# A change to a kernel

A Trainium2 kernel in raw Bass. Each change is traced through the code before it is run; then its result is given, and at the end why.

## The kernel

This version passes the check below. Parts that the changes do not touch are left out, as marked.

~~~python
from contextlib import ExitStack
import numpy as np
import concourse.bass as bass
from concourse import mybir
F32 = mybir.dt.float32
I32 = mybir.dt.int32
U32 = mybir.dt.uint32
BF16 = mybir.dt.bfloat16
F16 = mybir.dt.float16
ALU = mybir.AluOpType
ACT = mybir.ActivationFunctionType
AX_X = mybir.AxisListType.X
P = 128
B, S, D = 4, 256, 256
CTX = 128
T = B * S
TILES = T // P
KD = D // P
HALF = T // 2
PAIR = 1024
NORMS = 12
EPS = 1e-5
TWO_PI = 2.0 * np.pi
SIN_SCALE = float(np.float32(TWO_PI * (1 - 2e-7)))
ROUND = 1.5 * 2.0 ** 23
N_STATE, D_CONV, DT_RANK = 16, 4, 8
X_DBL = DT_RANK + 2 * N_STATE
MX_BLOCK, FP8_MAX = 32, 448.0
STAGE_SEMS = 64
class Order:
    def __init__(self, sem):
        self.sem, self.made, self.turn = sem, 0, None
    def mark(self, ins):
        self.made += 1
        ins.then_inc(self.sem, 1)
    def wait(self, eng):
        eng.wait_ge(self.sem, self.made if self.turn is None else self.turn + self.made)
    def link(self, eng, ins):
        self.mark(ins)
        self.wait(eng)
class Machine:
    def __init__(self, nc, ctx, dram):
# ... lines 43 to 46 left out
        self.hT = self.sb("hT", [P, KD, T])
# ... lines 48 to 57 left out
        self.h_ready = self.sem("h_ready")
# ... lines 59 to 62 left out
        self.pool_order = Order(self.sem("pool_order"))
        self.norm = -1
    def sb(self, name, shape, dt=F32):
        return self.ctx.enter_context(self.nc.sbuf_tensor(name, shape, dt))
    def sem(self, name):
        if self.stage_sems is None:
            return self.ctx.enter_context(self.nc.semaphore(name))
        self.stage_sems += 1
        assert self.stage_sems <= STAGE_SEMS
        return self.ctx.enter_context(self.nc.semaphore(name, num=self.first_stage_sem + self.stage_sems - 1))
    def pair(self, i, rows=P):
        return self.psum[0:rows, i * PAIR:(i + 1) * PAIR]
# ... lines 75 to 80 left out
    def weight_scope(self, last_stage):
        self.ctx = ExitStack()
        self.w_scope.append((last_stage, self.ctx))
    def drop_weights(self, stage):
        while self.w_scope and self.w_scope[-1][0] <= stage:
            self.w_scope.pop()[1].close()
    def load_weights(self, eng, groups):
        for group in groups:
            for name in self.w_loaded[group][2]:
# ... lines 90 to 96 stand in the diff
        for t in tiles:
            o.mark(nc.vector.bn_stats(m.stats[:, t, :], m.resid[:, t, :]))
        for t in tiles:
# ... lines 100 to 105 stand in the diff
        nc.vector.tensor_scalar(m.h[:, t, :], m.resid[:, t, :], m.moments[:, t, 0:1], m.rstd[:, 1, t:t + 1],
                                ALU.subtract, ALU.mult).then_inc(m.h_ready, 1)
def norm_gpsimd(m, pool, n):
    nc = m.nc
    for half in range(2):
        tiles = slice(half * TILES // 2, (half + 1) * TILES // 2)
        pool.wait_ge(m.moments_ready, 2 * n + half + 1)
        m.pool_order.link(pool, nc.gpsimd.tensor_scalar(m.rstd[:, 0, tiles], m.moments[:, tiles, 1], EPS, None, ALU.add))
        nc.gpsimd.tensor_tensor(m.rstd[:, 1, tiles], m.rstd[:, 0, tiles], m.minus_half[:, tiles], ALU.pow).then_inc(
            m.rstd_ready, 1)
def norm_tensor(m, pe, n):
    nc = m.nc
    for t in range(TILES):
        pe.wait_ge(m.h_ready, TILES * n + t + 1)
        for k in range(KD):
            at = k * PAIR + t * P
            ins = nc.tensor.transpose(m.psum[:, at:at + P], m.h[:, t, k * P:(k + 1) * P], m.ident[:])
        if t % 4 == 3:
            ins.then_inc(m.turned, 1)
def norm_scalar(m, act, j):
    nc = m.nc
    for half in range(2):
        act.wait_ge(m.turned, 2 * j + half + 1)
        for k in range(KD):
            cols = slice(half * HALF, (half + 1) * HALF)
            nc.scalar.activation(m.hT[:, k, cols], m.pair(k)[:, cols], ACT.Copy).then_inc(m.hT_ready, 1)
def wait_hT(m, eng, j, half=1):
    eng.wait_ge(m.hT_ready, 4 * j + 2 * (half + 1))
class Jobs:
    def __init__(self, m, label, first, jobs):
        self.m, self.first = m, first
# ... lines 137 to 139 left out
        self.emptied = {k: m.sem(label + "_emptied_" + k) for k in sorted(set(self.takers))}
    def at(self, name):
        return self.names.index(name)
    def pair(self, name, rows=P):
        return self.m.pair((self.first + self.at(name)) % 4, rows)
    def wait_room(self, eng, name):
        i = self.at(name) - 4
        if i >= 0:
            k = self.takers[i]
            eng.wait_ge(self.emptied[k], self.takers[:i + 1].count(k))
    def wait_filled(self, eng, name):
        eng.wait_ge(self.filled, self.at(name) + 1)
    def empty(self, name):
        return self.emptied[self.takers[self.at(name)]]
def project(m, pe, jobs, name, w, rhs, chunks, rows=P, turn=None):
    nc = m.nc
    jobs.wait_room(pe, name)
    out = jobs.pair(name, rows)
    for half in range(2):
        cols = slice(half * HALF, (half + 1) * HALF)
        if turn is not None:
            wait_hT(m, pe, turn, half)
        for k in range(chunks):
            ins = nc.tensor.matmul(out[:, cols], lhsT=w(k), rhs=rhs(k, cols), start=(k == 0), stop=(k == chunks - 1))
    ins.then_inc(jobs.filled, 1)
# ... lines 165 to 175 left out
def add_tokens(m, dve, jobs, names, scale=1.0, bias=None):
# ... lines 177 to 180 left out
    for q, name in enumerate(names):
        jobs.wait_filled(dve, name)
        r = m.resid[:, 4 * q:4 * q + 4, :]
        ps = jobs.pair(name).rearrange("p (t d) -> p t d", d=D)
        nc.vector.scalar_tensor_tensor(out=r, in0=ps, scalar=scale, in1=r, op0=ALU.mult,
                                       op1=ALU.add).then_inc(jobs.empty(name), 1)
def wcols(w, c):
    return lambda k: w[:, k, c * P:(c + 1) * P]
def feature_rhs(x):
    return lambda k, cols: x[:, k, cols]
def linear_attention(m, n, j):
    nc = m.nc
    w = m.w["l0_qkv"]
    jobs = Jobs(m, "l0a", 2, [(x + str(c), "vector" if x == "v" else "scalar") for c in range(KD) for x in "qkv"]
                + [("out0", "vector"), ("out1", "vector")])
# ... lines 196 to 201 left out
    with nc.Block(name="l0_attn") as block:
# ... lines 203 to 209 left out
        def _(pe):
# ... lines 211 to 213 left out
            for c in range(KD):
                for i, x in enumerate("qkv"):
                    project(m, pe, jobs, x + str(c), wcols(w, KD * i + c), feature_rhs(m.hT), KD,
                            turn=j if c + i == 0 else None)
# ... lines 218 to 221 left out
        def _(act):
            norm_scalar(m, act, j)
            for c in range(KD):
                for i, x in enumerate("qk"):
# ... lines 226 to 230 left out
                    nc.scalar.activation(r[i][:], jobs.pair(name), ACT.Relu).then_inc(jobs.empty(name), 1)
        @block.vector
        def _(dve):
# ... lines 234 to 236 left out
            for c in range(KD):
                dve.wait_ge(jobs.emptied["scalar"], 2 * c + 2)
# ... lines 239 to 241 left out
                o.wait(dve)
# ... lines 243 to 245 left out
                ins.then_inc(jobs.empty(name), 1)
                dve.wait_ge(jobs.empty(name), c + 1)
                o.mark(nc.vector.tensor_tensor_scan(sums[0][:], m.w["carry"][:], r[1][:], 0.0, ALU.mult, ALU.add))
                o.mark(nc.vector.tensor_tensor_scan(sums[1][:], m.w["carry"][:], e[1][:], 0.0, ALU.mult, ALU.add))
                o.wait(dve)
                for i in range(2):
                    o.mark(nc.vector.tensor_tensor(sums[i][:], e[0][:], sums[i][:], ALU.mult))
                o.wait(dve)
# ... lines 254 to 257 left out
def state_space(m, layer, n):
# ... lines 259 to 276 left out
    SLOTS = 4
    bc = [m.sb(g + f"bc{i}", [P, 2, T]) for i in range(SLOTS)]
    scratch = nc.dram_tensor(g + "scratch", (X_DBL, T), F32).ap()
# ... lines 280 to 287 left out
    GROUPS = N_STATE // SLOTS
    with nc.Block(name=g + "block") as block:
        @block.sync
        def _(sp):
# ... lines 292 to 294 left out
            rows = scratch[DT_RANK:X_DBL, :].rearrange("(a n) t -> n a t", n=N_STATE)
            for s in range(SLOTS):
                sp.dma_start(bc[s][:], rows[s].partition_broadcast(P)).then_inc(bc_in[s], 16)
# ... lines 298 to 303 left out
        def _(pool):
# ... lines 305 to 312 left out
            o.wait(pool)
            for c in range(KD):
                first = delta[:, c, :].rearrange("p (b s) -> p b s", s=S)[:, :, 0:1]
# ... lines 316 to 327 left out
        def _(pe):
            m.wait_weights(pe, g)
            for c in range(KD):
                for half in range(2):
                    cols = slice(half * HALF, (half + 1) * HALF)
# ... lines 333 to 336 left out
            for half in range(2):
                cols = slice(half * HALF, (half + 1) * HALF)
# ... lines 339 to 343 left out
            for c in range(KD):
                for half in range(2):
                    cols = slice(half * HALF, (half + 1) * HALF)
# ... lines 347 to 350 left out
            def add(c, rhs, start, stop):
                for half in range(2):
                    cols = slice(half * HALF, (half + 1) * HALF)
# ... lines 354 to 367 left out
            for q in range(2):
                for b in range(2 * q, 2 * q + 2):
                    for lh in range(2):
                        for c in range(KD):
                            at = q * PAIR + (2 * (b % 2) + lh) * D + c * P
# ... lines 373 to 376 left out
        def _(act):
# ... lines 378 to 405 left out
            with act.Fori(0, GROUPS) as i:
                for s in range(SLOTS):
                    for c in range(KD):
                        act.wait_ge(read_ready, i * (SLOTS * KD) + s * KD + c + 1)
                        at = i * SLOTS + s
# ... lines 411 to 463 left out
    def times(p, scalar, by, op0, op1, out=None):
        return ops.scalar_tensor_tensor(out=p if out is None else out, in0=p, scalar=scalar, in1=by, op0=op0, op1=op1)
# ... lines 466 to 470 left out
    times(p, 2.0, relu, ALU.mult, ALU.add, out=delta).then_inc(delta_ready, 1)
ROUTED_BY = 9
GROUP = 4
# ... lines 474 to 482 left out
def experts(m, n, j, tag, routed, top, rows, chunks, ahead, shared=0, normalize=False, floor=None):
# ... lines 484 to 489 left out
    BLOCKS = -(-((K * T + E * (P - 1)) // P) // GROUP) * GROUP
    GROUPS = BLOCKS // GROUP
    FEWEST = K * T // P // GROUP
    GONE = -2.0
    sb, sem = m.sb, lambda s: m.sem(tag + s)
# ... lines 495 to 502 left out
    before = sb(tag + "before", [P, TILES + 1, E])
# ... lines 504 to 510 left out
    turns = sb(tag + "turns", [P, GROUPS])
# ... lines 512 to 549 left out
    table = bank(4)[:, 0:BLOCKS]
# ... lines 551 to 559 left out
        sem(s) for s in ("logits", "less_max", "exps", "shared", "goes", "counted", "owner", "owners_filled",
                         "lists", "lanes", "tokens", "tabled", "table", "h_stored", "token", "x_turned",
                         "xT", "in_done", "silu", "gate", "g_turned", "gT", "down_done", "y", "filled",
                         "may_gather", "may_load", "accumulated", "latest", "latest_turned", "last"))
# ... lines 564 to 574 left out
    EARLIER = 16 if shared else 0
# ... lines 576 to 643 left out
    with nc.Block(name=tag + "block") as block:
        @block.sync
        def _(sp):
            for e in range(shared):
                at = shared_place(e)
# ... lines 649 to 677 left out
        def _(pool):
# ... lines 679 to 711 left out
            for c in range(K):
                if c < K - 1:
                    last = pool.value_load(last_block[0:1, c:c + 1], min_val=0, max_val=BLOCKS - 1)
# ... lines 715 to 725 left out
        def _(pe):
# ... lines 727 to 776 left out
            pe.wait_ge(table_ready, 1)
            def step(base, s, first, last):
                turn = lambda d: base * (16 // GROUP) + ((s - d) // GROUP + 1) * 16 + (EARLIER if d else 0)
                if not last:
                    pe.wait_ge(x_loaded[s % GROUP], turn(0))
                    if not first or s >= 2:
                        pe.wait_ge(xT_ready, base + (s - 1))
# ... lines 784 to 786 left out
                if (not first or s >= 1) and (not last or s < 1):
                    d = s - 1
                    pe.wait_ge(xT_ready, base + (d + 1))
                    pe.wait_ge(in_loaded[d % GROUP], turn(1))
                    if not first or d >= 2:
                        pe.wait_ge(gate_done, base + (d - 1))
# ... lines 793 to 796 left out
                if (not first or s >= 2) and (not last or s < 2):
                    d = s - 2
                    pe.wait_ge(gate_done, base + (d + 1))
                    if not first or d >= 2:
                        pe.wait_ge(gT_ready, base + (d - 1))
# ... lines 802 to 805 left out
                if not first or s >= 3:
                    d = s - 3
                    pe.wait_ge(gT_ready, base + (d + 1))
                    pe.wait_ge(down_loaded[d % GROUP], turn(3))
                    if not first or d >= 2:
                        pe.wait_ge(y_ready, base + d)
# ... lines 812 to 817 left out
        def _(act):
# ... lines 819 to 829 left out
            def step(base, s, first, last):
                if not last:
                    act.wait_ge(x_turned, base + (s + 1))
                    if not first or s >= 2:
                        act.wait_ge(in_done, base + (s - 1))
                    nc.scalar.activation(xT[s % 2][:], xT_ps[s % 2], ACT.Copy).then_inc(xT_ready, 1)
                if (not first or s >= 1) and (not last or s < 1):
                    d = s - 1
                    act.wait_ge(in_done, base + (d + 1))
                    if not first or d >= 2:
                        act.wait_ge(gate_done, base + (d - 1))
                    nc.scalar.activation(silu[d % 2][:], in_ps[d % 2][:, 0:F], ACT.Silu).then_inc(silu_done, 1)
                if not first:
                    d = s - 4
                    act.wait_ge(y_ready, base + (d + 2))
# ... lines 845 to 848 left out
        def _(dve):
            o = m.dve_order
            def pick(src, dst):
                for c in range(K):
                    o.mark(nc.vector.scalar_tensor_tensor(out=picked[c % 2][:], in0=number[:], scalar=float(c + 1),
                                                          in1=src[:], op0=ALU.is_equal, op1=ALU.mult))
                    if c:
                        dve.wait_ge(o.sem, o.made - 1)
                        o.mark(nc.vector.tensor_reduce(dst[:, c - 1, :], picked[(c - 1) % 2][:], AX_X, ALU.add))
                        o.wait(dve)
                o.wait(dve)
# ... lines 860 to 873 left out
            nc.vector.tensor_tensor(probs[:, :, 0:routed], logits[:, :, 0:routed],
                                    row[:].unsqueeze(2).to_broadcast([P, TILES, routed]), ALU.subtract).then_inc(less_max, 1)
# ... lines 876 to 882 left out
            o.wait(dve)
# ... lines 884 to 887 left out
            o.wait(dve)
# ... lines 889 to 926 left out
            for c in range(K):
# ... lines 928 to 933 left out
                dve.wait_ge(o.sem, o.made)
# ... lines 935 to 938 left out
            nc.vector.tensor_copy(token_of[:, 0:BLOCKS], table).then_inc(table_ready, 1)
# ... lines 940 to 945 left out
            def step(base, s, first, last):
                if (not first or s >= 2) and (not last or s < 2):
                    d = s - 2
                    dve.wait_ge(g_turned, base + (d + 1))
                    if not first or d >= 2:
                        dve.wait_ge(down_done, base + (d - 1))
                    nc.vector.tensor_copy(gatedT[d % 2][:], gT_ps[d % 2]).then_inc(gT_ready, 1)
                if (not first or s >= 1) and (not last or s < 1):
                    d = s - 1
                    dve.wait_ge(silu_done, base + (d + 1))
                    if not first or d >= 2:
                        dve.wait_ge(g_turned, base + (d - 1))
                    nc.vector.tensor_tensor(gated[d % 2][:], silu[d % 2][:], in_ps[d % 2][:, F:2 * F],
                                            ALU.mult).then_inc(gate_done, 1)
                if not first or s >= 3:
                    d = s - 3
                    dve.wait_ge(down_done, base + (d + 1))
                    if not first:
                        dve.wait_ge(y_stored[d % GROUP], base * (16 // GROUP) + (d // GROUP + 1) * 16)
# ... lines 965 to 982 left out
def rotate(m, dve, jobs, name, swapped, cos, sin, tmp, out, bias=(None, None)):
    nc, o = m.nc, m.dve_order
    for x, table, t, b in ((name, cos, tmp[0], bias[0]), (swapped, sin, tmp[1], bias[1])):
        jobs.wait_filled(dve, x)
        src = jobs.pair(x).rearrange("p (b s) -> p b s", s=S)
        if b is None:
            ins = nc.vector.tensor_tensor(t, src, table, ALU.mult)
        else:
            ins = nc.vector.scalar_tensor_tensor(out=t, in0=src, scalar=b, in1=table, op0=ALU.add, op1=ALU.mult)
        ins.then_inc(jobs.empty(x), 1)
        dve.wait_ge(jobs.empty(x), jobs.takers[:jobs.at(x) + 1].count("vector"))
    o.link(dve, nc.vector.tensor_tensor(out, tmp[0], tmp[1], ALU.add))
class Attention:
    LAG = 16
    BLOCK = 8
    QUAD = 4
    Q_PARTS = (0, 0, 1, 0, 2, 1)
    K_PARTS = (0, 1, 0, 2, 0, 1)
    SPANS = ((0, 1), (1, 2), (2, 4))
# ... lines 1002 to 1007 stand in the diff
        self.rows = len(self.Q_PARTS) * self.hd
        self.sides = 2 if self.rows + 3 <= 64 else 1
        self.tiles = heads // self.sides
        self.per = self.BLOCK // self.sides
        self.stride = self.hd + 1
        self.width = heads * self.stride
        self.keys = 384 if causal else 512
        self.maxima = 3 if causal else 2
        sb, sem = m.sb, lambda s: m.sem(tag + s)
        self.work = sb(tag + "work", [P, 4 * T])
        self.rotated, self.residue = ([self.work[:, (2 * k + i) * T:(2 * k + i + 1) * T] for i in range(2)] for k in range(2))
        self.tmp = [m.h[:, 4 * i:4 * i + 4, :].rearrange("p t d -> p (t d)") for i in range(2)]
        self.prob = [self.work[:, i * 512:(i + 1) * 512] for i in range(8)]
        mixed = sb(tag + "mixed", [P, 2, S])
        self.mixed = [mixed[:, i, :] for i in range(2)] + [m.hT[:, c, (B - 1) * S:] for c in range(KD)]
        self.parts = [sb(tag + f"parts{i}", [P, 3, T], BF16) for i in range(2 * KD)]
        self.packed = {x: sb(tag + f"{x}_packed", [P, self.tiles, T], BF16) for x in "qk"}
# ... lines 1025 to 1027 left out
        self.neg_parts = [sb(tag + f"neg_parts{i}", [P, 2, self.sides, 3, self.per], BF16) for i in range(2)]
        self.neg_rows = [sb(tag + f"neg_rows{i}", [3 * self.BLOCK, S], BF16) for i in range(2)]
        self.inv = sb(tag + "inv", [P, 2, self.BLOCK])
        self.out = m.h
        self.ident = sb(tag + "ident", [P, P], BF16)
        if causal:
            self.after = sb(tag + "after", [P, P], BF16)
        (self.rot_ready, self.high, self.residue_ready, self.middle, self.split, self.ones_ready, self.v_ones,
         self.v_ready, self.ident_ready, self.turn_filled, self.turn_emptied, self.neg_ready, self.scored, self.exp_done,
         self.mixed_filled, self.mixed_ready, self.inv_ready,
         self.whole_ready) = (
# ... lines 1039 to 1045 stand in the diff
        n, blocks = self.n, self.n // self.BLOCK
        found = []
        if s < n:
            found.append(("max", s))
        if s % 8 == 3 and 0 <= (s - 11) // 8 < blocks:
            found.append(("neg", (s - 11) // 8))
        if s % 8 == 6 and 0 <= (s - 30) // 8 < blocks:
            found.append(("out", (s - 30) // 8))
        per_batch = self.heads // self.BLOCK
# ... lines 1055 to 1061 left out
    def head(self, i):
        b, i = divmod(i, self.heads)
        if self.sides == 2:
            c, hh = i % 2, i // 2
            return b, 64 * c, hh, c * self.hpc + hh
        return b, 0, i, i
    def split_scalar(self, act, i, scale):
        x, parts = self.rotated[i % 2], self.parts[i]
        act.wait_ge(self.rot_ready, i + 1)
        self.m.nc.scalar.activation(parts[:, 0, :], x, ACT.Copy, scale=scale).then_inc(self.high, 1)
        act.wait_ge(self.residue_ready, i + 1)
        self.m.nc.scalar.activation(parts[:, 1, :], self.residue[i % 2], ACT.Copy).then_inc(self.middle, 1)
    def rest_vector(self, dve, i, scale):
        nc, x, parts = self.m.nc, self.rotated[i % 2], self.parts[i]
        dve.wait_ge(self.high, i + 1)
        if i >= 2:
# ... lines 1078 to 1110 stand in the diff
            parts, neg = self.neg_parts[k % 2], self.neg[k % 2]
            if self.causal:
                pool.wait_ge(self.whole_ready, k + 1)
            else:
                pool.wait_ge(self.turn_emptied, self.slot("max", k * self.BLOCK + self.BLOCK - 1) + 1)
            if k >= 2:
                pool.wait_ge(self.turn_filled, self.slot("neg", k - 2) + 1)
            x = neg[:, 0:2, :].rearrange("p q (h c) -> p q c h", c=self.sides)
            rest = self.neg_rest[:].rearrange("p q (c h) -> p q c h", c=self.sides)
            o.link(pool, nc.gpsimd.tensor_copy(parts[:, :, :, 0, :], x))
            o.link(pool, nc.gpsimd.tensor_tensor(rest, x, parts[:, :, :, 0, :], ALU.subtract))
            o.link(pool, nc.gpsimd.tensor_copy(parts[:, :, :, 1, :], rest))
            nc.gpsimd.tensor_tensor(parts[:, :, :, 2, :], rest, parts[:, :, :, 1, :], ALU.subtract).then_inc(self.neg_ready, 1)
            pool.wait_ge(self.neg_ready, k + 1)
            b, _, tile, _ = self.head(k * self.BLOCK)
            pool.wait_ge(self.turn_emptied, self.slot("neg", k) + 1)
            for c in range(self.sides):
                rows = self.neg_rows[k % 2][c * 3 * self.per:(c + 1) * 3 * self.per, :]
                dst = self.packed["q"][64 * c + self.rows:64 * c + self.rows + 3, tile:tile + self.per, b * S:(b + 1) * S]
                pool.dma_start(dst, rows).then_inc(self.neg_loaded[k % 2], 16)
    def tensor(self, pe, before_last):
        nc, m, n = self.m.nc, self.m, self.n
        step = self.sides
        def room(kind, i):
            at = self.slot(kind, i)
            if at >= 3:
# ... lines 1137 to 1144 stand in the diff
            out = room("max", i)
            q, k = (self.packed[x][base:base + self.rows, tile, b * S:(b + 1) * S] for x in "qk")
            if not self.causal:
                for qt in range(2):
                    ins = nc.tensor.matmul(out[:, qt * S:(qt + 1) * S], lhsT=q[:, qt * P:(qt + 1) * P], rhs=k, start=True,
                                           stop=True)
            else:
                for qt in range(2):
                    for kt in range(qt + 1):
                        at = (qt + kt) * P
                        ins = nc.tensor.matmul(out[:, at:at + P], lhsT=q[:, qt * P:(qt + 1) * P], rhs=k[:, kt * P:(kt + 1) * P],
                                               start=True, stop=kt < qt)
                    ins = nc.tensor.matmul(out[:, at:at + P], lhsT=self.ident[:], rhs=self.after[:], start=False, stop=True)
            ins.then_inc(self.turn_filled, 1)
        def turned(i):
            b, base, tile, _ = self.head(i)
            block = i // self.BLOCK
            if i % self.BLOCK == 0:
                pe.wait_ge(self.neg_loaded[block % 2], 16 * self.sides * (block // 2 + 1))
# ... lines 1164 to 1166 left out
            q, k = (self.packed[x][base:base + self.rows + 3, tile, b * S:(b + 1) * S] for x in "qk")
            if not self.causal:
# ... lines 1169 to 1171 left out
            else:
                for kt in range(2):
                    cols = slice(kt * S, kt * S + (2 - kt) * P)
# ... lines 1175 to 1179 left out
        def mix(quad):
# ... lines 1181 to 1184 left out
            for j in range(self.QUAD):
                for kt in range(2):
# ... lines 1187 to 1189 left out
                    first = kt * P if self.causal else 0
# ... lines 1191 to 1202 left out
        def back(k):
            pe.wait_ge(self.mixed_ready, 2 * k + 2)
            out = room("out", k)
            for qt in range(2):
                for half in range(2):
                    at = qt * S + half * P
# ... lines 1209 to 1211 left out
        def features(b):
            pe.wait_ge(self.turn_emptied, self.slot("out", (b + 1) * self.heads // self.BLOCK - 1) + 1)
            out = room("outT", b)
            for c in range(KD):
                for qt in range(2):
                    at = c * S + qt * P
                    ins = nc.tensor.transpose(out[:, at:at + P], self.out[:, 2 * b + qt, c * P:(c + 1) * P], m.ident[:])
            ins.then_inc(self.turn_filled, 1)
        pe.wait_ge(self.ident_ready, 2 if self.causal else 1)
        pe.wait_ge(self.v_ready, 2)
        make = {"max": natural, "neg": negative, "out": back, "outT": features}
        last = n // self.BLOCK - 1
# ... lines 1224 to 1252 left out
    def vector(self, dve, before_last):
        nc, n, hd = self.m.nc, self.n, self.hd
        last = ("outT", B - 1)
        for s in range(n + 40):
            for kind, i in self.slots_of(s):
                if (kind, i) == last:
                    before_last()
                at = self.slot(kind, i)
                dve.wait_ge(self.turn_filled, at + 1)
# ... lines 1262 to 1269 left out
                elif kind == "neg":
                    if i >= 2:
                        dve.wait_ge(self.neg_loaded[i % 2], 16 * self.sides * (i // 2))
                    ins = nc.vector.tensor_copy(self.neg_rows[i % 2][:], bank[0:3 * self.BLOCK, 0:S])
                elif kind == "out":
# ... lines 1275 to 1277 left out
                    nc.vector.reciprocal(self.inv[:], src[:, :, :, hd]).then_inc(self.inv_ready, 1)
                    dve.wait_ge(self.inv_ready, i + 1)
                    b, h = divmod(i * self.BLOCK, self.heads)
                    dst = self.out[:, 2 * b:2 * b + 2, h * hd:(h + self.BLOCK) * hd].rearrange("p q (h d) -> p q h d", d=hd)
                    ins = nc.vector.tensor_tensor(dst, src[:, :, :, 0:hd],
                                                  self.inv[:].unsqueeze(3).to_broadcast([P, 2, self.BLOCK, hd]), ALU.mult)
                else:
                    dst = self.m.hT[:, :, i * S:(i + 1) * S]
                    ins = nc.vector.tensor_copy(dst, bank.rearrange("p (c s) -> p c s", c=KD))
                ins.then_inc(self.turn_emptied, 1)
                if kind == "max" and self.causal and i % self.BLOCK == self.BLOCK - 1:
                    dve.wait_ge(self.turn_emptied, at + 1)
                    nc.vector.tensor_tensor(self.neg[k % 2][:, 1, :], self.neg[k % 2][:, 1, :], self.neg[k % 2][:, 2, :],
                                            ALU.min).then_inc(self.whole_ready, 1)
def softmax_attention(m, n, j, tag, heads, causal):
    nc = m.nc
# ... lines 1294 to 1320 stand in the diff
                    m.wait_weights(pool, tag)
# ... lines 1322 to 1342 stand in the diff
            for k in sorted(jobs.emptied):
                pe.wait_ge(jobs.emptied[k], jobs.takers.count(k))
            def out(name, batches):
                pe.wait_ge(a.turn_emptied, a.slot("outT", batches - 1) + 1)
                project_tokens(m, pe, ends, (name,), lambda k, t: m.hT[:, k, (t + 4 * ends.at(name)) * P:][:, 0:P],
                               lambda k, t: w("o")[:, k, :], KD)
            def first_half():
                pe.wait_ge(a.exp_done, a.n)
                out("out0", 2)
            a.tensor(pe, first_half)
            pe.wait_ge(a.mixed_ready, a.n // a.QUAD)
# ... lines 1354 to 1364 stand in the diff
            for q in range(2):
                name = f"v{q}"
                jobs.wait_filled(act, name)
                src = jobs.pair(name).rearrange("p (t h d) -> p t h d", t=4, d=a.hd)
                dst = a.v[:, 4 * q:4 * q + 4, 0:a.width].rearrange("p t (h w) -> p t h w", w=a.stride)[:, :, :, 0:a.hd]
                nc.scalar.activation(dst, src, ACT.Copy).then_inc(jobs.empty(name), 1)
            act.wait_ge(jobs.emptied["scalar"], 2)
            act.sem_inc(a.v_ready, 2)
            a.scalar(act)
# ... lines 1374 to 1399 stand in the diff
            turn(1)
            for i in range(2, 2 * KD + 2):
                a.rest_vector(dve, i - 2, scales[i - 2])
# ... lines 1403 to 1411 stand in the diff
                r = m.resid[:, 4 * q:4 * q + 4, :]
                nc.vector.tensor_tensor(r, ends.pair(name).rearrange("p (t d) -> p t d", d=D), r,
                                        ALU.add).then_inc(ends.empty(name), 1)
            def add_first():
                if not self_attn:
                    dve.wait_ge(biased, 1)
                add("out0")
            a.vector(dve, add_first)
            add("out1")
def feature_attention(m, n, j):
# ... lines 1422 to 1424 left out
    HPC, HD = 8, 16
    chunks = [("q", 0), ("q", 1), ("k", 0)]
    jobs = Jobs(m, tag + "in", 2, [(f"{x}{c}{s}", "vector") for x, c in chunks for s in ("", "s")]
                + [("v", "vector"), ("norm", "scalar")] + [(f"p{x}{c}", "vector") for x, c in chunks]
                + [("t0", "scalar"), ("t1", "scalar"), ("out0", "vector"), ("out1", "vector")])
    tmp = [m.sb(tag + f"rot{i}", [P, B, S]) for i in range(2)]
    x = {f"{k}{c}": m.sb(tag + f"{k}{c}", [P, T]) for k, c in chunks}
    sq = {f"{k}{c}": m.sb(tag + f"sq_{k}{c}", [P, T]) for k, c in chunks}
    feats = {"q0": m.pair(1), "q1": sq["q1"][:], "k0": sq["k0"][:]}
    v = m.sb(tag + "v", [P, TILES, P])
    norm = m.sb(tag + "norm", [P, len(chunks), TILES, HPC])
    whole = m.sb(tag + "whole", [P, T])
# ... lines 1437 to 1440 left out
    (rotated, turns_ready, feats_ready, v_ready, pair_done, weight_done, value_done, att_done) = (
        m.sem(tag + s) for s in ("rotated", "turns", "feats", "v_ready", "pair", "weight", "value", "att"))
    def head_products(eng, ops, c, t, step, done):
# ... lines 1444 to 1448 left out
        else:
            g = weight[c].rearrange("p k q -> p q k").unsqueeze(2).to_broadcast([P, HPC, HD, HPC])
            vt = v[:, t, :].rearrange("p (k d) -> p d k", d=HD).unsqueeze(1).to_broadcast([P, HPC, HD, HPC])
            ops.tensor_tensor(value_prod[c][:], g, vt, ALU.mult).then_inc(done, 1)
# ... lines 1453 to 1455 left out
    scratch = nc.dram_tensor(tag + "scratch", (B, 2 * HPC, S, HD), F32).ap()
    with nc.Block(name=tag + "block") as block:
        @block.sync
        def _(sp):
# ... lines 1460 to 1463 left out
            rows = scratch.rearrange("b h (s r) d -> b (h s) (r d)", r=HD).rearrange("b (q p) f -> b p q f", p=P)
            for b in range(B):
                sp.wait_ge(stored[b], 32)
                sp.dma_start(m.h[:, 2 * b:2 * b + 2, :], rows[b]).then_inc(att_back, 16)
# ... lines 1468 to 1482 left out
        def _(pe):
            norm_tensor(m, pe, n)
            m.wait_weights(pe, tag)
            hT = feature_rhs(m.hT)
# ... lines 1487 to 1497 left out
            for i, (k, c) in enumerate(chunks):
                pe.wait_ge(rotated, i + 1)
                for t in range(TILES):
                    at = (i * TILES + t) * HPC
# ... lines 1502 to 1518 left out
            pe.wait_ge(jobs.emptied["scalar"], 3)
# ... lines 1520 to 1522 left out
        def _(act):
            norm_scalar(m, act, j)
            jobs.wait_filled(act, "norm")
            nc.scalar.activation(norm[:].rearrange("p a t h -> p (a t h)"),
                                 jobs.pair("norm")[:, 0:len(chunks) * TILES * HPC], ACT.Sqrt).then_inc(jobs.empty("norm"), 1)
            for i, (k, c) in enumerate(chunks):
                act.wait_ge(turns_ready, i + 1)
                nc.scalar.activation(feats[f"{k}{c}"], sq[f"{k}{c}"][:], ACT.Sin, scale=SIN_SCALE).then_inc(feats_ready, 1)
            for c in range(KD):
                jobs.wait_filled(act, f"t{c}")
                nc.scalar.activation(m.hT[:, c, :], jobs.pair(f"t{c}"), ACT.Copy, scale=2.0 / HD).then_inc(jobs.empty(f"t{c}"), 1)
        @block.vector
        def _(dve):
# ... lines 1536 to 1538 left out
            tables = [w(t)[:].unsqueeze(1).to_broadcast([P, B, S]) for t in ("cos", "sin")]
# ... lines 1540 to 1547 left out
            nc.vector.tensor_tensor(v[:], jobs.pair("v").rearrange("p (t d) -> p t d", d=P),
                                    w("v_b")[:].unsqueeze(1).to_broadcast([P, TILES, P]), ALU.add).then_inc(jobs.empty("v"), 1)
            dve.wait_ge(jobs.empty("v"), 2 * len(chunks) + 1)
            dve.sem_inc(v_ready, 1)
            dve.wait_ge(jobs.empty("norm"), 1)
# ... lines 1553 to 1556 left out
            for i, (k, c) in enumerate(chunks):
# ... lines 1558 to 1560 left out
                heads = lambda a: a.rearrange("p (x f) -> p x f", f=HD)
                r = norm[:, i, :, :].rearrange("p t h -> p (t h)").unsqueeze(2).to_broadcast([P, TILES * HPC, HD])
                nc.vector.tensor_tensor(heads(f), heads(jobs.pair(name)), r, ALU.mult).then_inc(jobs.empty(name), 1)
                dve.wait_ge(jobs.empty(name), jobs.takers[:jobs.at(name) + 1].count("vector"))
                o.link(dve, nc.vector.tensor_scalar(heads(f)[:, :, 8:16], heads(f)[:, :, 8:16], 0.25, None, ALU.add))
                o.link(dve, nc.vector.tensor_scalar(whole[:], f, ROUND, -ROUND, ALU.add, ALU.add))
                nc.vector.tensor_tensor(f, f, whole[:], ALU.subtract).then_inc(turns_ready, 1)
                dve.wait_ge(turns_ready, i + 1)
# ... lines 1569 to 1587 left out
def context_mixing(m, n, j):
# ... lines 1589 to 1591 left out
    jobs = Jobs(m, tag + "in", 2, [("q", "scalar"), ("k", "scalar"), ("e0", "scalar"), ("e1", "scalar"),
                                   ("t0", "scalar"), ("t1", "scalar"), ("out0", "vector"), ("out1", "vector")])
# ... lines 1594 to 1600 left out
    with nc.Block(name=tag + "block") as block:
# ... lines 1602 to 1605 left out
        def _(pe):
# ... lines 1607 to 1611 left out
            pe.wait_ge(jobs.emptied["scalar"], 2)
# ... lines 1613 to 1622 left out
            for half in range(2):
                name = f"t{half}"
                jobs.wait_room(pe, name)
                for b in range(2 * half, 2 * half + 2):
                    for nt in range(2):
                        for mt in range(2):
                            at = (b % 2 * 2 + nt) * S + mt * P
# ... lines 1630 to 1632 left out
            pe.wait_ge(jobs.emptied["scalar"], 6)
# ... lines 1634 to 1636 left out
        def _(act):
            norm_scalar(m, act, j)
            m.wait_weights(act, tag)
            for x, dst in (("q", q), ("k", k)):
                jobs.wait_filled(act, x)
                nc.scalar.activation(dst[:], jobs.pair(x), ACT.Identity, bias=w(x + "_b")[:, 0:1]).then_inc(jobs.empty(x), 1)
            for half in range(2):
# ... lines 1644 to 1648 left out
                ins.then_inc(jobs.empty(name), 1)
            for half in range(2):
                name = f"t{half}"
                jobs.wait_filled(act, name)
                nc.scalar.activation(attT[:, 4 * half:4 * half + 4, :].rearrange("p t s -> p (t s)"), jobs.pair(name),
                                     ACT.Copy).then_inc(jobs.empty(name), 1)
# ... lines 1655 to 1668 left out
def gated_recurrence(m, n, j):
# ... lines 1670 to 1673 left out
    jobs = Jobs(m, tag + "in", 2, [(f"{x}{c}", "scalar") for x in kinds for c in range(KD)]
                + [("out0", "vector"), ("out1", "vector")])
    val = {x: m.sb(tag + x, [P, KD, T]) for x in kinds}
    part = m.sb(tag + "part", [P, T])
    att = m.sb(tag + "att", [P, KD, T])
    bias_ready, att_ready = m.sem(tag + "bias"), m.sem(tag + "att")
    with nc.Block(name=tag + "block") as block:
# ... lines 1681 to 1686 left out
        def _(pe):
            norm_tensor(m, pe, n)
            m.wait_weights(pe, tag)
            for x in kinds:
                for c in range(KD):
                    project(m, pe, jobs, f"{x}{c}", wcols(w(x), c), feature_rhs(m.hT), KD,
                            turn=j if x == kinds[0] and c == 0 else None)
# ... lines 1694 to 1726 left out
def mx_round(m, eng, ops, o, x, work, scale, inv, scaled=True):
# ... lines 1728 to 1731 left out
    o.link(eng, nc.vector.tensor_reduce(scale, blocks(x), AX_X, ALU.max, apply_absolute_value=True))
# ... lines 1733 to 1738 left out
    ins = ops.tensor_tensor(x, x, work, ALU.subtract)
# ... lines 1740 to 1743 left out
def mx_feed_forward(m, n, j):
# ... lines 1745 to 1747 left out
    INNER = 1024
    KI = INNER // P
    natural = {x: m.sb(tag + "nat_" + x, [P, 2 * INNER]) for x in ("gate", "up", "down")}
    gateT, upT = (m.sb(tag + x + "T", [P, KD, INNER]) for x in ("gate", "up"))
    downT = m.sb(tag + "downT", [P, KI, D])
    work = m.sb(tag + "work", [P, 2 * INNER])
    scales = [m.sb(tag + f"scale{i}", [P, 2 * INNER // MX_BLOCK]) for i in range(2)]
# ... lines 1755 to 1765 left out
    with nc.Block(name=tag + "block") as block:
# ... lines 1767 to 1777 left out
        def _(pe):
            def turn_weight(i):
# ... lines 1780 to 1783 left out
                for k in range(2):
                    for f in range(KI):
                        if x == "down":
                            chunk, part = 4 * k + f // 2, f % 2
# ... lines 1788 to 1792 left out
            def up(t):
                if t:
                    pe.wait_ge(inner_done, t)
                for p, wt in enumerate((gateT, upT)):
                    for half in range(2):
                        if t and p and half:
                            turn(t - 1)
                        for k in range(KD):
                            cols = slice(half * 512, (half + 1) * 512)
# ... lines 1802 to 1804 left out
            def turn(t):
# ... lines 1806 to 1932 left out
def decoder(nc, dram, out):
    with ExitStack() as ctx:
# ... lines 1935 to 1965 left out
        first = nc.free_semaphores[0]
# ... lines 1967 to 1992 left out
def constants():
# ... lines 1994 to 2015 left out
    freq = 10000.0 ** -(np.arange(2) / 2)
    by_feature = f // 16
    axis, which = by_feature // 4, by_feature % 4 // 2
    turns = freq[which] / TWO_PI * np.where(by_feature % 2, 1, -1)
# ... lines 2020 to 2058 left out
        for part in range(2):
# ... lines 2060 to 2108 left out
~~~

## The check

Each version is built for the chip and then run in the instruction-level simulator with its race detector on. The run must end, and the outputs must be finite and agree with the reference within bounds. A version can fail by a data race, a semaphore race, a deadlock, NaN or inf, wrong values, a read of memory that it has not written, or a refusal by the build. The simulator fills memory that was never written with NaN and refuses most reads of bytes that still belong to an earlier tile. The race detector takes semaphore waits and drains, with what follows from them, as order. Queue order serves between TensorE's matmuls and transposes, except in the row-tile case below; on another engine it does not order a compute instruction's write after an earlier compute instruction's read, whatever the distance. It also counts as data races, when nothing orders them, two engines on one PSUM bank and 32-partition quadrant, reads included; two matmuls from different row tiles of one tiling mode into one bank and quadrant; and two Pool instructions in which different Q7 cores both read or both write the same 16 partitions, the cores being counted from each operand's start partition. A wait on an engine's compute instruction covers its earlier compute instructions. Most reads of SBUF or PSUM bytes last written under another tensor's name are refused, padding included.

## Change 1, to the kernel above

~~~diff
--- before.py
+++ after.py
@@ -90,7 +90,7 @@
                 eng.dma_start(self.w[name][:], self.dram[name]).then_inc(self.w_loaded[group][0], 16)
     def wait_weights(self, eng, group):
         eng.wait_ge(self.w_loaded[group][0], self.w_loaded[group][1])
-def norm_vector(m, dve, n):
+def norm_vector(m, dve, n, meanwhile=None):
     nc, o = m.nc, m.dve_order
     for half in range(2):
         tiles = range(half * TILES // 2, (half + 1) * TILES // 2)
@@ -100,6 +100,8 @@
             dve.wait_ge(o.sem, o.made - len(tiles) + 1 + t - tiles[0])
             ins = nc.vector.bn_aggr(m.moments[:, t, :], m.stats[:, t, :])
         ins.then_inc(m.moments_ready, 1)
+    if meanwhile is not None:
+        meanwhile()
     for t in range(TILES):
         if t % (TILES // 2) == 0:
             dve.wait_ge(m.rstd_ready, 2 * n + 1 + t // (TILES // 2))
@@ -1002,6 +1004,7 @@
     ONES = float(np.array([0x3F803F80], np.uint32).view(np.float32)[0])
     def __init__(self, m, tag, heads, causal):
         self.m, self.causal, self.heads = m, causal, heads
+        self.order = [(x, c) for c in range(KD) for x in range(2)] if causal else [(x, c) for x in (1, 0) for c in range(KD)]
         self.hpc = heads // KD
         self.hd = D // heads
         self.n = B * heads
@@ -1039,7 +1042,9 @@
             sem(s) for s in ("rot_ready", "high", "residue", "middle", "split", "ones", "v_ones", "v_ready", "ident",
                              "turn_filled", "turn_emptied", "neg_ready", "scored", "exp_done", "mixed_filled",
                              "mixed_ready", "inv_ready", "whole_ready"))
-        self.loaded = [sem(f"loaded{i}") for i in range(len(self.SPANS))]
+        self.last_split = sem("last_split")
+        self.first_loaded = [sem(f"first_loaded{c}") for c in range(KD)]
+        self.loaded = [None] + [sem(f"loaded{i}") for i in range(1, len(self.SPANS))]
         self.neg_loaded = m.neg_sems[tag]
         self.slots = [x for s in range(self.n + 40) for x in self.slots_of(s)]
     def slots_of(self, s):
@@ -1078,33 +1083,38 @@
             dve.wait_ge(self.split, i - 1)
         nc.vector.scalar_tensor_tensor(out=self.residue[i % 2], in0=x, scalar=scale, in1=parts[:, 0, :], op0=ALU.mult,
                                        op1=ALU.subtract).then_inc(self.residue_ready, 1)
-    def low_vector(self, dve, i):
+    def low(self, eng, ops, i, made):
         parts = self.parts[i]
-        dve.wait_ge(self.middle, i + 1)
-        self.m.nc.vector.tensor_tensor(parts[:, 2, :], self.residue[i % 2], parts[:, 1, :],
-                                       ALU.subtract).then_inc(self.split, 1)
-    def load(self, eng, i, c, x):
+        eng.wait_ge(self.middle, i + 1)
+        ops.tensor_tensor(parts[:, 2, :], self.residue[i % 2], parts[:, 1, :], ALU.subtract).then_inc(made, 1)
+    def load(self, eng, span, i, part):
+        x, c = self.order[i]
         base, tile = (64 * c, 0) if self.sides == 2 else (0, c * self.hpc)
-        cols = slice(self.SPANS[i][0] * S, self.SPANS[i][1] * S)
-        for r, part in enumerate((self.Q_PARTS, self.K_PARTS)[x]):
-            rows = slice(base + r * self.hd, base + (r + 1) * self.hd)
-            eng.dma_start(self.packed["qk"[x]][rows, tile:tile + self.hpc, cols], self.parts[2 * c + x][:, part, cols]).then_inc(
-                self.loaded[i], 16)
+        cols = slice(self.SPANS[span][0] * S, self.SPANS[span][1] * S)
+        for r, at in enumerate((self.Q_PARTS, self.K_PARTS)[x]):
+            if at == part:
+                rows = slice(base + r * self.hd, base + (r + 1) * self.hd)
+                loaded = self.loaded[span] if span else self.first_loaded[c]
+                eng.dma_start(self.packed["qk"[x]][rows, tile:tile + self.hpc, cols], self.parts[i][:, part, cols]).then_inc(
+                    loaded, 16)
     def sync(self, sp):
-        for i in range(len(self.SPANS)):
-            for c in range(KD):
-                for x in range(2):
-                    if i == 0:
-                        sp.wait_ge(self.split, KD * c + x + 1)
-                        if c == 0 and x == 1:
-                            sp.wait_ge(self.ones_ready, 1)
-                    self.load(sp, i, c, x)
-    def gpsimd_ones(self, pool):
-        nc = self.m.nc
+        for span in range(len(self.SPANS)):
+            for i, (x, c) in enumerate(self.order):
+                if span == 0 and x == 1:
+                    sp.wait_ge(self.ones_ready, 1)
+                last = i == 2 * KD - 1
+                made = ((self.high, i + 1), (self.middle, i + 1), (self.last_split, 1) if last else (self.split, i + 1))
+                for part in range(3):
+                    if span == 0:
+                        sp.wait_ge(*made[part])
+                    self.load(sp, span, i, part)
+    def gpsimd(self, pool, n, meanwhile):
+        nc, o = self.m.nc, self.m.pool_order
+        pool.wait_ge(self.m.h_ready, TILES * (n + 1))
+        nc.gpsimd.memset(self.packed["k"][:].bitcast(F32), self.ONES).then_inc(self.ones_ready, 1)
         nc.gpsimd.memset(self.v[:], 1.0).then_inc(self.v_ones, 1)
-    def gpsimd(self, pool, meanwhile):
-        nc, o = self.m.nc, self.m.pool_order
-        nc.gpsimd.memset(self.packed["k"][:].bitcast(F32), self.ONES).then_inc(self.ones_ready, 1)
+        for i in range(2 * KD - 1):
+            self.low(pool, nc.gpsimd, i, self.split)
         for k in range(self.n // self.BLOCK):
             if k == 2:
                 meanwhile()
@@ -1137,8 +1147,12 @@
                 pe.wait_ge(self.turn_emptied, at - 2)
             return self.bank(at % 3)
         def natural(i):
-            b, base, tile, _ = self.head(i)
-            if i % self.heads == 0:
+            b, base, tile, h = self.head(i)
+            if b == 0 and h == i:
+                for c in range(KD):
+                    if i == (0 if self.sides == 2 else c * self.hpc):
+                        pe.wait_ge(self.first_loaded[c], 16 * 2 * len(self.Q_PARTS))
+            elif i % self.heads == 0:
                 for span, loaded in zip(self.SPANS, self.loaded):
                     if b == span[0]:
                         pe.wait_ge(loaded, 16 * KD * 2 * len(self.Q_PARTS))
@@ -1294,27 +1308,28 @@
     self_attn = causal
     w = lambda name: m.w[tag + name]
     a = Attention(m, tag, heads, causal)
-    scales = (a.hd ** -0.5, 1.0) * KD
-    names = [] if self_attn else ["angle"]
-    for c in range(KD):
-        names += [f"q{c}", f"q{c}s", f"k{c}", f"k{c}s"]
+    scales = [1.0 if x else a.hd ** -0.5 for x, _ in a.order]
+    names = []
+    for x, c in a.order:
+        names += ["qk"[x] + str(c), "qk"[x] + f"{c}s"]
     jobs = Jobs(m, tag + "in", 2, [(x, "vector") for x in names] + [("v0", "scalar"), ("v1", "scalar")])
     ends = Jobs(m, tag + "end", 2, [("out0", "vector"), ("out1", "vector")])
-    tmp = [t.rearrange("p (b s) -> p b s", s=S) for t in a.tmp]
+    own = a.tmp if self_attn else [m.sb(tag + f"tmp{i}", [P, T])[:] for i in range(2)]
+    tmp = [t.rearrange("p (b s) -> p b s", s=S) for t in own]
     if self_attn:
         tables = [w(x)[:].unsqueeze(1).to_broadcast([P, B, S]) for x in ("cos", "sin")]
     else:
         turns = [m.sb(tag + f"turns{i}", [P, T]) for i in range(2)]
         whole = a.rotated
         tables = [t[:].rearrange("p (b s) -> p b s", s=S) for t in turns]
-        turns_ready, table_ready, biased = m.sem(tag + "turns"), m.sem(tag + "table"), m.sem(tag + "biased")
+        angle = m.pair(1)
+        angle_filled, turns_ready, table_ready, biased = (m.sem(tag + s) for s in ("angle", "turns", "table", "biased"))
     with nc.Block(name=tag + "block") as block:
         @block.sync
         def _(sp):
             a.sync(sp)
         @block.gpsimd
         def _(pool):
-            a.gpsimd_ones(pool)
             norm_gpsimd(m, pool, n)
             def add_bias():
                 if not self_attn:
@@ -1322,21 +1337,29 @@
                     pool.wait_ge(m.h_ready, TILES * (n + 1))
                     nc.gpsimd.tensor_tensor(m.resid[:], m.resid[:], w("o_b")[:].unsqueeze(1).to_broadcast([P, TILES, D]),
                                             ALU.add).then_inc(biased, 1)
-            a.gpsimd(pool, add_bias)
+            a.gpsimd(pool, n, add_bias)
         @block.tensor
         def _(pe):
-            norm_tensor(m, pe, n)
-            m.wait_weights(pe, tag)
             hT = feature_rhs(m.hT)
             keys = hT if self_attn else lambda k, cols: m.ctxT[:, cols]
             kc = KD if self_attn else 1
+            started = 0
             if not self_attn:
-                project(m, pe, jobs, "angle", lambda k: w("freq")[:], lambda k, cols: w("pos")[:, cols], 1)
-            for c in range(KD):
-                project(m, pe, jobs, f"q{c}", wcols(w("q"), c), hT, KD, turn=None if c else j)
-                project(m, pe, jobs, f"q{c}s", wcols(w("q"), KD + c), hT, KD)
-                project(m, pe, jobs, f"k{c}", wcols(w("k"), c), keys, kc)
-                project(m, pe, jobs, f"k{c}s", wcols(w("k"), KD + c), keys, kc)
+                m.wait_weights(pe, tag)
+                for half in range(2):
+                    cols = slice(half * HALF, (half + 1) * HALF)
+                    ins = nc.tensor.matmul(angle[:, cols], lhsT=w("freq")[:], rhs=w("pos")[:, cols], start=True, stop=True)
+                ins.then_inc(angle_filled, 1)
+                project(m, pe, jobs, "k0", wcols(w("k"), 0), keys, kc)
+                project(m, pe, jobs, "k0s", wcols(w("k"), KD), keys, kc)
+                started = 1
+            norm_tensor(m, pe, n)
+            m.wait_weights(pe, tag)
+            for x, c in a.order[started:]:
+                name, rhs, chunks = ("k", keys, kc) if x else ("q", hT, KD)
+                first = j if (x, c) == a.order[started] else None
+                project(m, pe, jobs, f"{name}{c}", wcols(w(name), c), rhs, chunks, turn=first)
+                project(m, pe, jobs, f"{name}{c}s", wcols(w(name), KD + c), rhs, chunks)
             src = m.hT if self_attn else m.ctxT[:].unsqueeze(1)
             project_tokens(m, pe, jobs, ("v0", "v1"), lambda k, t: src[:, k, t * P:(t + 1) * P],
                            lambda k, t: w("v")[:, k, :], kc)
@@ -1354,11 +1377,11 @@
             out("out1", B)
         @block.scalar
         def _(act):
-            norm_scalar(m, act, j)
             if not self_attn:
                 act.wait_ge(turns_ready, 2)
                 for i in range(2):
                     nc.scalar.activation(turns[i][:], turns[i][:], ACT.Sin, scale=SIN_SCALE).then_inc(table_ready, 1)
+            norm_scalar(m, act, j)
             for i, scale in enumerate(scales):
                 a.split_scalar(act, i, scale)
             act.wait_ge(a.v_ones, 1)
@@ -1374,26 +1397,27 @@
         @block.vector
         def _(dve):
             o = m.dve_order
-            norm_vector(m, dve, n)
+            def angles():
+                dve.wait_ge(angle_filled, 1)
+                o.mark(nc.vector.tensor_scalar(turns[0][:], angle, 0.25, None, ALU.add))
+                o.mark(nc.vector.tensor_copy(turns[1][:], angle))
+                o.wait(dve)
+                for i in range(2):
+                    o.mark(nc.vector.tensor_scalar(whole[i], turns[i][:], ROUND, -ROUND, ALU.add, ALU.add))
+                o.wait(dve)
+                for i in range(2):
+                    nc.vector.tensor_tensor(turns[i][:], turns[i][:], whole[i], ALU.subtract).then_inc(turns_ready, 1)
+            norm_vector(m, dve, n, None if self_attn else angles)
             m.wait_weights(dve, tag)
             if self_attn:
                 nc.vector.tensor_copy(a.after[:], m.w["causal"][:]).then_inc(a.ident_ready, 1)
             nc.vector.tensor_copy(a.ident[:], m.ident[:]).then_inc(a.ident_ready, 1)
             if not self_attn:
-                jobs.wait_filled(dve, "angle")
-                ps = jobs.pair("angle")
-                o.mark(nc.vector.tensor_scalar(turns[0][:], ps, 0.25, None, ALU.add))
-                nc.vector.tensor_copy(turns[1][:], ps).then_inc(jobs.empty("angle"), 1)
-                dve.wait_ge(jobs.emptied["vector"], 1)
-                for i in range(2):
-                    o.mark(nc.vector.tensor_scalar(whole[i], turns[i][:], ROUND, -ROUND, ALU.add, ALU.add))
-                o.wait(dve)
-                for i in range(2):
-                    nc.vector.tensor_tensor(turns[i][:], turns[i][:], whole[i], ALU.subtract).then_inc(turns_ready, 1)
                 dve.wait_ge(table_ready, 2)
             def turn(i):
-                x = ("q", "k")[i % 2] + str(i // 2)
-                rotate(m, dve, jobs, x, x + "s", tables[0], tables[1], tmp,
+                x, c = a.order[i]
+                name = "qk"[x] + str(c)
+                rotate(m, dve, jobs, name, name + "s", tables[0], tables[1], tmp,
                        a.rotated[i % 2].rearrange("p (b s) -> p b s", s=S))
                 dve.sem_inc(a.rot_ready, 1)
             turn(0)
@@ -1403,9 +1427,7 @@
                 if i < 2 * KD:
                     dve.wait_ge(a.residue_ready, i - 1)
                     turn(i)
-                if i >= 3:
-                    a.low_vector(dve, i - 3)
-            a.low_vector(dve, 2 * KD - 1)
+            a.low(dve, nc.vector, 2 * KD - 1, a.last_split)
             def add(name):
                 q = ends.at(name)
                 ends.wait_filled(dve, name)
~~~

### Trace

1. Hunks in order.
- `norm_vector` gains `meanwhile`, called between the `bn_aggr` loops and the writes of `m.h`.
- `Attention.order` lists (x, c): causal q0,k0,q1,k1; cross k0,k1,q0,q1.
- Semaphores: new `last_split`, `first_loaded[2]`; `loaded` becomes [None, s1, s2].
- `low` runs on Pool for i=0..2 (`split`) and on DVE for i=3 (`last_split`).
- `load`/`sync` issue DMAs part by part.
- The Pool memset of `v` moves after `norm_gpsimd`, and those of `packed["k"]` and `v` now follow a wait on `h_ready`.
- `natural` waits on `first_loaded` for batch 0.
- Cross attention: `angle` leaves `Jobs` for `m.pair(1)`, own `tmp` tiles are added, k0/k0s are projected before `norm_tensor`, and ACT does Sin before `norm_scalar`.

2. Is PSUM pair 1 safe for `angle`? PE writes `angle` (columns 1024..2047, banks 2 and 3) and increments `angle_filled`. DVE waits for 1, then reads it twice inside `angles()`. `norm_tensor` transposes k=1 into columns from 1024, but only after `pe.wait_ge(m.h_ready, TILES * n + t + 1)`. Those increments sit on DVE instructions after the two reads, and both reads were marked and waited by `o.wait(dve)`. The `h_ready` wait therefore orders the overwrite.

3. Job pairs in cross. With `first`=2: k0 pair 2, k0s pair 3, k1 pair 0, k1s pair 1, q0 pair 2. The early k0/k0s use banks 4..7, while the transposes and ACT's evacuation use banks 0..3. k1 now lands in pair 0, which `norm_scalar` reads. Can it hit a bank ACT still reads? k1 is `a.order[1]`, so `turn=j`. Half 0 writes bank 0 after `hT_ready` reaches 4j+2, when ACT has finished banks 0 and 2. Half 1 writes bank 1 after 4j+4. k1s comes later still. No conflict.

4. Job counts. Names without `angle` are eight vector jobs, then v0 and v1. PE emits k0,k0s,k1,k1s,q0,q0s,q1,q1s, so `filled` matches `at(name)+1`. `wait_room` for q0 wants emptied vector ≥1, which `rotate` of k0 supplies. `turn(i)` consumes in the same order, and its count of "vector" up to the name is 1, 2, ..., 8. v0 takes pair 2 and v1 pair 3, and PE waits for all emptied counts before attention uses the banks.

5. Causal order: q0,k0,q1,k1, `started`=0, q0 gets `turn=j` in pair 2, as before.

6. Early rotate of k0 in cross. DVE may rotate k0 while PE still transposes `m.h`. The old `tmp` aliased `m.h`; `own` now gives separate [P,T] tiles for cross. In the causal case `tmp` stays on `m.h`, but `wait_filled` of q0 follows all transposes in PE's completion order. `m.h` as `out` is written much later, behind `turn_filled`. No overwrite.

7. Angle tables. DVE writes `turns`, then `whole` (that is, `rotated`), each with marks and waits, then subtracts with `turns_ready`. ACT waits for 2, runs Sin in place, and increments `table_ready`. DVE waits for 2 before `rotate` writes `rotated[0]`, so the write after its own earlier read of `whole` is covered through ACT. `rotate`'s tmp reuse is covered by `o.link`.

8. Deadlock over the new ACT order? ACT waits `turns_ready`; DVE waits `angle_filled`; PE's angle needs only weights. DVE then needs `rstd_ready`, which Pool gives after `moments_ready`, incremented before `meanwhile`. Pool next waits `h_ready` TILES*(n+1), which DVE supplies without anything further from Pool. `turned` feeds ACT afterwards. No cycle.

9. The low parts. Pool `low(0)` waits middle 1, subtracts into `parts[0][:,2]`, split=1; likewise 2 and 3. Does DVE overwrite `residue` early? `rest_vector(2)` waits split ≥1, so low(0) has read residue[0]; `rest_vector(3)` waits split ≥2 for residue[1]. `low` itself waited `middle`, so ACT's read is covered too. ACT middle(i) needs residue_ready i+1, and low(0) needs only middle 1, so that chain advances. DVE's `low(3)` waits middle 4 and uses its own semaphore, so `split` has one incrementing engine. The Pool operands are SBUF, the same kind of mixed fp32/bf16 subtract Pool already does for `neg_parts`.

10. `sync`. For i=0: waits high 1, middle 1, split 1; i=2: 3,3,3; i=3: 4,4, last_split 1. Every k load follows `ones_ready` 1, so the memset cannot land over DMA data. Parts 0, 1 and 2 cover all six entries of Q_PARTS or K_PARTS once. `first_loaded[c]` receives 12 DMAs, 192, and `natural` waits 16*2*6=192. `loaded[1]` gets 4*6*16=384 against 16*2*2*6=384. All waits are full totals, so concurrent DMAs sharing a semaphore cannot satisfy one early.

11. `natural` in batch 0. With two sides, i=0 waits both c. At i=1 h=hpc, and the `elif` fails since i % heads is not 0. With one side (hd 16, hpc 8), i=0 waits c=0 and i=8 waits c=1, whose tiles start at 8. For b=1, `elif` finds `loaded[1]`; b=2 finds `loaded[2]`; b=3 matches no span start, being within (2,4). `None` pairs only with b=0, which never reaches that loop at i=0 because h==i.

12. `prob` aliases `rotated` and `residue`. Could exponentials begin before the c=1 lows have read residue? `slots_of` gives max 0..7 before neg 0 at s=11, and max 8 at s=8 precedes it. So PE waited `first_loaded[1]` before any scored head, and those loads followed split 3 and `last_split`. In cross the c=0 and c=1 loads both include late indices. `scored` hence covers DVE's and Pool's reads.

13. Memset of `v`: ACT writes `v` after `v_ones`. Pool reaches that memset before any `middle` wait, so ACT is not stuck.

14. Semaphores: Attention goes from 21 to 23, plus `angle`; with two Jobs and the named cross ones this is near 32, below 64. SBUF grows by 2*4096 bytes in cross; the total cannot be formed since tiles and weight sizes are left out. Where `ctxT` is filled is also left out; its reader k0 still follows `wait_weights` and the block entry, but no longer the `h_ready` wait.

15. Weighing. No printed line gives a race, cycle, wrong count or unwritten read. The riskiest new access is k1 writing pair 0 right behind ACT's evacuation, closed by `wait_hT(m, pe, turn, half)`; next is `prob` over `residue`, closed by `last_split` through the loads. The residual risk is space for the 8 KiB of tmp and the hidden `ctxT` setup. The forecast is a pass.

Verdict before the run: it passes the check (chance of passing: 83 in 100).

### Result

The version passed the check. It also gave the right result on a Trainium2 chip.

## Why change 1 passed

A near version failed with a semaphore race:

~~~text
SemaphoreRace: DVE (I-4850) increments semaphore 207:l1a_split from 3 to 4 and is not ordered after SP (I-3252)'s wait for it >= 3, which can be met by Pool (I-3329) (incremented it to 3) and also by this update: on hardware the wait may pass after either.
~~~

From that version to this one (the hunks that bear on the fault; one other is left out):

~~~diff
--- before.py
+++ after.py
@@ -1043,4 +1043,5 @@
                              "turn_filled", "turn_emptied", "neg_ready", "scored", "exp_done", "mixed_filled",
                              "mixed_ready", "inv_ready", "whole_ready"))
+        self.last_split = sem("last_split")
         self.first_loaded = [sem(f"first_loaded{c}") for c in range(KD)]
         self.loaded = [None] + [sem(f"loaded{i}") for i in range(1, len(self.SPANS))]
@@ -1083,8 +1084,8 @@
         nc.vector.scalar_tensor_tensor(out=self.residue[i % 2], in0=x, scalar=scale, in1=parts[:, 0, :], op0=ALU.mult,
                                        op1=ALU.subtract).then_inc(self.residue_ready, 1)
-    def low(self, eng, ops, i):
+    def low(self, eng, ops, i, made):
         parts = self.parts[i]
         eng.wait_ge(self.middle, i + 1)
-        ops.tensor_tensor(parts[:, 2, :], self.residue[i % 2], parts[:, 1, :], ALU.subtract).then_inc(self.split, 1)
+        ops.tensor_tensor(parts[:, 2, :], self.residue[i % 2], parts[:, 1, :], ALU.subtract).then_inc(made, 1)
     def load(self, eng, span, i, part):
         x, c = self.order[i]
@@ -1102,7 +1103,9 @@
                 if span == 0 and x == 1:
                     sp.wait_ge(self.ones_ready, 1)
-                for part, made in enumerate((self.high, self.middle, self.split)):
+                last = i == 2 * KD - 1
+                made = ((self.high, i + 1), (self.middle, i + 1), (self.last_split, 1) if last else (self.split, i + 1))
+                for part in range(3):
                     if span == 0:
-                        sp.wait_ge(made, i + 1)
+                        sp.wait_ge(*made[part])
                     self.load(sp, span, i, part)
     def gpsimd(self, pool, n, meanwhile):
@@ -1112,5 +1115,5 @@
         nc.gpsimd.memset(self.v[:], 1.0).then_inc(self.v_ones, 1)
         for i in range(2 * KD - 1):
-            self.low(pool, nc.gpsimd, i)
+            self.low(pool, nc.gpsimd, i, self.split)
         for k in range(self.n // self.BLOCK):
             if k == 2:
@@ -1424,5 +1428,5 @@
                     dve.wait_ge(a.residue_ready, i - 1)
                     turn(i)
-            a.low(dve, nc.vector, 2 * KD - 1)
+            a.low(dve, nc.vector, 2 * KD - 1, a.last_split)
             def add(name):
                 q = ends.at(name)
~~~

In `low`, the third parts of indices 0 to 2 are made by Pool, that of index 3 by DVE. A counting wait names no engine, so it is sound only if no later increment can reach the awaited value early.

In the near version both engines incremented `self.split`. SP waited for 3 before loading part 2 of `parts[2]`. Pool's third increment needs `middle` 3; DVE's needs `middle` 4 and is ordered only behind `split` 2, through `rest_vector(3)`. Nothing put it after Pool's third subtract or SP's wait. The message names this: DVE's 3 to 4 "is not ordered after SP (I-3252)'s wait for it >= 3". With Pool late, DVE's increment could make the count 3 and release the DMA before Pool's subtract wrote that part; no chip run of the near version is shown.

Here `self.low(pool, nc.gpsimd, i, self.split)` leaves `split` to Pool, and DVE marks `last_split`, awaited by `(self.last_split, 1) if last else (self.split, i + 1)`. Before the change DVE alone incremented `split`. The rule comes from the message and the check's terms.

The trace in hindsight. The forecast was right. Step 9 decided it: "so `split` has one incrementing engine", with step 10 matching SP's waits 3,3,3 and then 4,4, `last_split` 1. Recounted: 12 loads give 192, 24 give 384, cross `tmp` adds 8192 bytes per partition, and 18+1+2+2 gives 23 semaphores. Step 15 named the pair 0 write as the riskiest access and did not list the `split` hazard that the near version met, which step 9 had closed. Step 12 leans on left-out `scored` and exponential lines, and step 14 on the unseen `ctxT` setup and space total. The pass settles those two doubts for the build and the simulator, and the chip run gave the right result.

To carry over. When part of a loop's work moves to another engine, check every semaphore the two would share: if a wait for an intermediate count can be met by the other engine's unordered increment, the wait no longer shows which result is ready.
